# A change to a kernel

A Trainium2 kernel in raw Bass. Each change is traced through the code before it is run; then its result is given, and at the end why.

## The inputs

The reference program's inputs, by name, type and shape:

~~~text
x: float32 [8, 64, 256]
ctx_1024: float32 [8, 1024, 256]
mask_BxSxS2_ik1: int32 [8, 64, 1024]
L0_xattn_w_q: float32 [256, 256]
L0_xattn_w_k: float32 [256, 256]
L0_xattn_w_v: float32 [256, 256]
L0_xattn_w_o: float32 [256, 256]
L0_xattn_b_q: float32 [256]
L0_xattn_b_k: float32 [256]
L0_xattn_b_v: float32 [256]
L0_xattn_b_o: float32 [256]
L0_attn_log_dt: float32 [256, 1]
L0_attn_inv_w_real: float32 [256, 16]
L0_attn_w_imaginary: float32 [256, 16]
L0_attn_B: float32 [256, 16, 2]
L0_attn_P: float32 [1, 256, 16, 2]
L0_attn_C: float32 [256, 16, 2]
L0_attn_D: float32 [256]
L0_ffn_keys: float32 [16, 256]
L0_ffn_w1: float32 [16, 1024, 256]
L0_ffn_b1: float32 [16, 1024]
L0_ffn_w2: float32 [16, 256, 1024]
L0_ffn_b2: float32 [16, 256]
L0_ffn_rw: float32 [16, 256]
L0_ffn_rb: float32 [16]
L1_xattn_gamma: float32 [256]
L1_xattn_beta: float32 [256]
L1_attn_W_in: float32 [1024, 256]
L1_attn_W_out: float32 [256, 512]
L1_attn_W_sB: float32 [16, 512]
L1_attn_W_sC: float32 [16, 512]
L1_attn_W_sD1: float32 [128, 512]
L1_attn_W_sD2: float32 [512, 128]
L1_attn_conv_w: float32 [512, 1, 4]
L1_attn_conv_b: float32 [512]
L1_attn_A_param: float32 [512, 16]
L1_attn_D_param: float32 [512]
L1_ffn_gate_w: float32 [8, 256]
L1_ffn_wg: float32 [8, 128, 256]
L1_ffn_wu: float32 [8, 128, 256]
L1_ffn_wd: float32 [8, 256, 128]
L1_ffn_sg: float32 [128, 256]
L1_ffn_su: float32 [128, 256]
L1_ffn_sd: float32 [256, 128]
~~~

## The kernel

This version passes the check below. Parts that the changes do not touch are left out, as marked.

~~~python
from contextlib import ExitStack
import concourse.bass as bass
import numpy as np
from concourse import mybir
F32 = mybir.dt.float32
F32R = mybir.dt.float32r
I32 = mybir.dt.int32
ACT = mybir.ActivationFunctionType
ALU = mybir.AluOpType
AX = mybir.AxisListType
P = 128
B, S, D = 8, 64, 256
KEYS = 1024
TOK = B * S
TC = TOK // P
DC = D // P
KC = KEYS // P
HEADS, DH = 16, 16
# ... lines 19 to 21 left out
NSTATE, MODES = 16, 5
# ... lines 23 to 26 left out
DI, DISCR, KER = 512, 128, 4
CC = DI // P
# ... lines 29 to 31 left out
UNITS = FC
GS = 2
# ... lines 34 to 39 left out
def columns(widths):
    at, out = 0, {}
# ... lines 42 to 45 left out
FIRST, FIRST_W = columns([("wq", DC * 2 * D), ("bq", STACKS), ("wk", DC * D), ("bk", DC), ("wv", DC * D)])
TABLE, TABLE_W = columns([
# ... lines 48 to 50 left out
LATER, LATER_W = columns([
# ... lines 52 to 57 left out
def part(tile, layout, name):
    a, b = layout[name]
    return tile[:, a:b]
class Order:
    def __init__(self, eng, sem):
        self.eng, self.sem, self.count = eng, sem, 0
# ... lines 64 to 68 left out
    def step(self, ins):
        self.mark(ins)
        self.settle()
# ... lines 72 to 76 left out
def build(nc, d, out, upto="F"):
    ctx = ExitStack()
    with ctx:
        names = set()
        def sem(name):
            assert name not in names
            names.add(name)
            return ctx.enter_context(nc.semaphore(name))
# ... lines 85 to 87 left out
        def sb(region, name, shape, dt=F32):
            width = int(np.prod(shape[1:])) * 4
            at = place[region]
            place[region] = at + -(-width // 64) * 64
            assert place[region] <= ends[region], (name, region, place[region] - ends[region])
            return nc.alloc_sbuf_tensor_at(name, shape, dt, offset=at)
        first = sb("common", "first", [P, FIRST_W])
        table = sb("common", "table", [P, TABLE_W])
        later = sb("common", "later", [P, LATER_W])
        rows = sb("common", "rows", [P, ROWS_W])
        b2 = sb("common", "b2", [E0, D])
        X = sb("common", "X", [P, TC, D])
# ... lines 100 to 110 left out
        ident = part(table, TABLE, "ident")
        ones = part(table, TABLE, "ones")
        raw = [sb("stage", f"raw{k}", [P, EW]) for k in range(2)]
        place["stage"] = base + STAGE_AT
        ctx_hi, ctx_lo = [], []
        for k in range(2):
            ctx_hi.append(sb("stage", f"ctx_hi{k}", [P, DC, KEYS], F32R))
            ctx_lo.append(sb("stage", f"ctx_lo{k}", [P, DC, KEYS], F32R))
        top = place["phase"]
        ctx_raw = sb("phase", "ctx_raw", [P, DC, KEYS])
        w_kv = [[sb("phase", f"w_{n}_{part_of}", [P, DC, D], F32R) for part_of in ("hi", "lo")] for n in "kv"]
        k_stack = sb("phase", "k_stack", [P, STACKS, KEYS], F32R)
        V = sb("phase", "V", [P, KC, D])
        probs = [sb("phase", f"probs{k}", [P, KEYS]) for k in range(2)]
        probsT = [sb("phase", f"probsT{k}", [P, KC, PAIRS, P]) for k in range(DC)]
        q_part = [sb("phase", f"q_{n}", [P, STACKS, TOK], F32R) for n in ("hi", "lo")]
        q_stack = [sb("phase", f"q_stack_{n}", [P, STACKS, 4, S], F32R) for n in ("hi", "lo")]
        negmax_raw = [sb("phase", f"negmax_raw{k}", [P, 1]) for k in range(2)]
        negmax = [sb("phase", f"negmax{k}", [P, 1]) for k in range(2)]
        sums = [sb("phase", f"sums{k}", [P, PAIRS]) for k in range(DC)]
        inv_sums = [sb("phase", f"inv_sums{k}", [P, PAIRS]) for k in range(DC)]
        inv_diag = sb("phase", "inv_diag", [P, PAIRS, P])
        own = sb("phase", "own", [P, 4, S])
        attn = sb("phase", "attn", [P, DC, P])
        s4 = {n: sb("phase", "s4_" + n, [P, DC * NSTATE]) for n in ("wr", "wi", "ew")}
        s4v = sb("phase", "s4_v", [P, 7, DC * NSTATE])
        s4t = sb("phase", "s4_t", [P, DC * NSTATE])
        s4g = [sb("phase", f"s4_g{k}", [P, MODES, DC * NSTATE]) for k in range(6)]
        s4p = sb("phase", "s4_p", [P, 8, MODES * DC, NSTATE])
        s4s = sb("phase", "s4_s", [P, 14, MODES, DC])
        s4dt = sb("phase", "s4_dt", [P, DC])
        s4l = [sb("phase", f"s4_l{k}", [P, B, DC, MODES]) for k in range(2)]
        place["phase"] = top
        conv = [sb("phase", f"conv{k}", [P, DC, TOK]) for k in range(2)]
        w_hi, w_lo = [], []
        for k in range(2):
            w_hi.append(sb("phase", f"w_hi{k}", [P, EW], F32R))
            w_lo.append(sb("phase", f"w_lo{k}", [P, EW], F32R))
        x_hi = sb("phase", "x_hi", [P, DC, TOK], F32R)
        x_lo = sb("phase", "x_lo", [P, DC, TOK], F32R)
        h_full = [sb("phase", f"h_full{k}", [P, TOK]) for k in range(2)]
        h_hi = [sb("phase", f"h_hi{k}", [P, TOK], F32R) for k in range(4)]
        h_lo = [sb("phase", f"h_lo{k}", [P, TOK], F32R) for k in range(4)]
        logits = sb("phase", "logits", [P, TC, E0])
        squares = sb("phase", "squares", [P, D])
        sumsq = sb("phase", "sumsq", [P, TC])
        above = sb("phase", "above", [P, TC, E0, E0])
        tied = sb("phase", "tied", [P, TC, E0, E0])
        rank = sb("phase", "rank", [P, TC, E0])
        best = sb("phase", "best", [P, TC])
        gate = sb("phase", "gate", [P, TC, E0])
        gateT = sb("phase", "gateT", [E0, TC, P])
        place["phase"] = top
        place["stage"] = base + STAGE_AT
        mask = [sb("phase", f"mask{k}", [P, KEYS], I32) for k in range(2)]
        ctxT2, ctxN2 = [], []
        for p in range(TC):
            ctxT2.append(sb("phase" if p else "stage", f"ctxT2{p}", [P, 2, DC, KEYS]))
            ctxN2.append(sb("phase" if p else "stage", f"ctxN2{p}", [P, 2, KC, D]))
        probs2 = [sb("phase", f"probs2{k}", [P, KEYS]) for k in range(2)]
        probsT2 = sb("phase", "probsT2", [P, KC, P])
        mask += [sb("phase", f"mask{p}", [P, KEYS], I32) for p in range(2, TC)]
        place["phase"] = top
        place["stage"] = base + STAGE_AT
        Bbc = sb("phase", "Bbc", [P, NSTATE, TOK])
        Cbc = sb("phase", "Cbc", [P, NSTATE, TOK])
        a_pad = sb("phase", "a_pad", [P, CC, B, S + KER - 1])
        aT = sb("phase", "aT", [P, CC, TOK])
        gT = sb("phase", "gT", [P, CC, TOK])
# ... lines 180 to 189 stand in the diff
        wf = [sb("phase", f"wf{k}", [P, 3 * D]) for k in range(FB)]
        place["phase"] = top
        act_f = [sb("phase", f"act_f{k}", [P, TOK]) for k in range(FB)]
        hid_f = [sb("phase", f"hid_f{k}", [P, TOK]) for k in range(FB)]
        logits1 = sb("phase", "logits1", [P, TC, ROUTED1])
        above1 = sb("phase", "above1", [P, TC, ROUTED1, ROUTED1])
        tied1 = sb("phase", "tied1", [P, TC, ROUTED1, ROUTED1])
        rank1 = sb("phase", "rank1", [P, TC, ROUTED1])
        best1 = sb("phase", "best1", [P, TC])
        gate1 = sb("phase", "gate1", [P, TC, E1])
        banks = ctx.enter_context(nc.psum_tensor("banks", [P, 8, 512], F32))
        def pb(i):
            return banks[:, i, :] if isinstance(i, int) else banks[:, bass.ds(i, 1), :].rearrange("p a n -> p (a n)")
        def two(i):
            return banks[:, 2 * i:2 * i + 2, :].rearrange("p a n -> p (a n)")
        loaded = {n: sem("loaded_" + n) for n in ("x", "first", "table", "later", "rows", "b2")}
# ... lines 206 to 208 left out
        dve_step, pool_step, act_step = sem("dve_step"), sem("pool_step"), sem("act_step")
# ... lines 210 to 236 left out
        mixed_taken = sem("mixed_taken")
        expa_ready, pads_ready, ag_done, a_ready, g_ready = (sem(n) for n in ("expa_ready", "pads_ready", "ag_done", "a_ready", "g_ready"))
        conv1_ready, a_silu, bc_done, bc_ready = (sem(n) for n in ("conv1_ready", "a_silu", "bc_done", "bc_ready"))
        low_done, low_ready, step_done, abs_ready, soft_ready, drive_ready = (
            sem(n) for n in ("low_done", "low_ready", "step_done", "abs_ready", "soft_ready", "drive_ready"))
        soft_taken, relu_ready, inject_free = sem("soft_taken"), sem("relu_ready"), sem("inject_free")
# ... lines 243 to 248 stand in the diff
        gu_done, silu1_ready, hid_ready, down1_done, combined1 = (
            sem(n) for n in ("gu_done", "silu1_ready", "hid_ready", "down1_done", "combined1"))
        def piece_at(b, step, last=False):
            return 8 * b + (3 + step - (last and step > NEXT_KEYS_AT[0]))
        block = ctx.enter_context(nc.Block())
        @block.sync
        def _(sp):
            sp.dma_start(X[:], d["x"].rearrange("(c p) n -> p c n", p=P)).then_inc(loaded["x"], 16)
# ... lines 257 to 260 left out
            sp.dma_start(later[:], d["later"]).then_inc(loaded["later"], 16)
            sp.dma_start(b2[:], d["b2"]).then_inc(loaded["b2"], 16)
            with sp.Fori(0, B - 1) as n:
                sp.wait_ge(ctx_lo_ready, DC * n + DC)
                sp.dma_start(ctx_raw[:], d["ctxT"][bass.ds(n + 1, 1)].rearrange("a p c n -> p (a c) n")).then_inc(ctx_loaded, 16)
# ... lines 266 to 272 left out
            if upto >= "C":
                with sp.Fori(0, E0 // 2 - 1) as n:
                    for k in range(2):
                        sp.wait_ge(lo_done, 8 * n + 4 * (k + 1))
                        sp.dma_start(raw[k][:], d["w0"][bass.ds(2 * n + (2 + k), 1)].rearrange("a p n -> p (a n)"))\
                            .then_inc(raw_loaded[k], 16)
            if upto >= "D":
                for p in range(TC):
                    if p == 0:
                        sp.wait_ge(lo_done, 4 * E0)
                    elif p == 1:
                        sp.wait_ge(down_done, UNITS * (E0 - 1))
                    elif p == 2:
# ... lines 286 to 292 left out
            if upto >= "F":
# ... lines 294 to 296 left out
                with sp.Fori(0, E1 // FB - 1) as n:
                    for k in range(FB):
                        sp.wait_ge(down1_done, FB * n + (k + 1))
                        sp.dma_start(wf[k][:], d["w1"][bass.ds(FB * n + (FB + k), 1)].rearrange("a p n -> p (a n)"))\
                            .then_inc(wf_loaded[k], 16)
            sp.wait_ge(x_updated, "ABCDEF".index(upto) + 1)
            sp.dma_start(out.rearrange("(c p) n -> p c n", p=P), X[:]).then_inc(stored, 16)
            sp.wait_ge(stored, 16)
        @block.gpsimd
        def _(pool):
            order = Order(pool, pool_step)
            def rstd_of(k):
                pool.wait_ge(var_ready, k)
                nc.gpsimd.tensor_tensor(rstd[:], vareps[:], part(table, TABLE, "minus_half"), ALU.pow)\
# ... lines 311 to 332 left out
            def filter_taps():
# ... lines 334 to 344 left out
                pool.wait_ge(loaded["later"], 16)
# ... lines 346 to 454 left out
                nc.gpsimd.tensor_tensor(taps[:, 0, :], taps[:, 0, :], part(later, LATER, "D"), add).then_inc(taps_ready, 1)
            pool.wait_ge(loaded["table"], 16)
            rstd_of(1)
            for j, n in enumerate(("wk", "wv")):
                pool.wait_ge(w_hi_ready, j + 1)
                nc.gpsimd.tensor_tensor(w_kv[j][1][:], part(first, FIRST, n).rearrange("p (c n) -> p c n", c=DC),
                                        w_kv[j][0][:].bitcast(F32), ALU.subtract).then_inc(w_lo_ready, 1)
# ... lines 462 to 508 left out
            keys3 = part(later, LATER, "keys").rearrange("p (c e) -> p c e", c=DC)
            rw3 = part(later, LATER, "rw").rearrange("p (c e) -> p c e", c=DC)
            order.step(nc.gpsimd.tensor_tensor(key_sum[:], keys3, keys3, ALU.add))
            nc.gpsimd.tensor_tensor(key_sum[:], key_sum[:], rw3, ALU.add).then_inc(keys_ready, 1)
            order.step(nc.gpsimd.tensor_tensor(key_sq[:], keys3, keys3, ALU.mult))
            nc.gpsimd.tensor_scalar(key_sq[:], key_sq[:], -1.0, 0.0, ALU.mult, ALU.add).then_inc(keys_ready, 1)
# ... lines 515 to 520 left out
            def mask_term(p):
                pool.wait_ge(mask_loaded[p], 16)
                nc.gpsimd.tensor_scalar(mask[p][:].bitcast(F32), mask[p][:], 0, NEG * 16, ALU.is_equal, ALU.mult)\
                    .then_inc(maskneg_ready, 1)
            def rstd_of_pair(p):
                pool.wait_ge(var_ready, 4 + p + 1)
                nc.gpsimd.tensor_tensor(stat2[:, p, 3:4], stat2[:, p, 2:3], part(table, TABLE, "minus_half")[:, 0:1], ALU.pow)\
                    .then_inc(rstd_ready, 1)
            mask_term(0)
            mask_term(1)
            rstd_of(4)
            mask_term(2)
            mask_term(3)
            for p in range(TC):
                rstd_of_pair(p)
            if upto == "D":
# ... lines 537 to 543 stand in the diff
            rstd_of(5 + TC)
            def injected(m, first_chunk):
                for g in range(GROUPS):
                    if first_chunk:
                        pool.wait_ge(Bbc_ready, GS * (g + 1))
                    pool.wait_ge(drive_ready, 1 if first_chunk else CC)
                    if g >= 2 or not first_chunk:
                        pool.wait_ge(scanned, GROUPS * m + (g - 1))
                        pool.sem_inc(inject_free, 1)
                    nc.gpsimd.tensor_tensor(inject[g % 2][:], Bbc[:, GS * g:GS * (g + 1), :],
                                            over(drive_of(m), GS, 1), ALU.mult).then_inc(inject_ready, 1)
            def drive_of(m):
                return drive[:].rearrange("p c n -> p (c n)")[:, bass.ds(m * TOK, TOK)]
            injected(0, True)
            with pool.Fori(1, CC) as m:
# ... lines 559 to 563 left out
        def _(act):
            def transposed(k):
                act.wait_ge(xt_done, 2 * k - 1)
                nc.scalar.activation(xnT[:, 0, :], pb(0), ACT.Copy).then_inc(xt0_ready, 1)
            def context_high(b, k):
                act.wait_ge(ctx_loaded, 16 * b + 16)
                for c in range(DC):
                    nc.scalar.activation(ctx_hi[k][:, c, :], ctx_raw[:, c, :], ACT.Copy).then_inc(ctx_hi_ready, 1)
            def key_piece(piece, c, half):
                act.wait_ge(proj_done, piece)
                for g in range(2):
                    at = slice(64 * g, 64 * g + 64)
                    nc.scalar.activation(k_stack[at, DC * c + g, half * 512:(half + 1) * 512], pb(4)[at, :], ACT.Identity,
                                         bias=part(first, FIRST, "bk")[at, c:c + 1]).then_inc(k_hi_ready, 1)
            def batch(b, par, last):
                for i in range(8):
# ... lines 580 to 585 left out
                    elif not (isinstance(b, int) and b == 0):
                        second_half(b - 1, 7)
                    act.wait_ge(max_ready, 8 * b + (i + 1))
                    if i >= 2 or not (isinstance(b, int) and b == 0):
                        act.wait_ge(t_done, 16 * b + 2 * (i - 1))
                    nc.scalar.activation(probs[i % 2][:], two(i % 2), ACT.Exp, bias=negmax[i % 2][:], scale=0.25,
# ... lines 592 to 594 left out
            def second_half(b, i):
                c, j = divmod(i, PAIRS)
                act.wait_ge(t_done, 16 * b + 2 * i + 2)
                nc.scalar.activation(probsT[c][:, KC // 2:KC, j, :], pb(6).rearrange("p (k n) -> p k n", n=P),
                                     ACT.Copy).then_inc(pt1_ready, 1)
            act.wait_ge(loaded["first"], 16)
            for j, n in enumerate(("wk", "wv")):
                nc.scalar.activation(w_kv[j][0][:], part(first, FIRST, n).rearrange("p (c n) -> p c n", c=DC), ACT.Copy)\
# ... lines 603 to 611 left out
            act.wait_ge(loaded["later"], 16)
            nc.scalar.activation(s4dt[:], part(later, LATER, "log_dt"), ACT.Exp).then_inc(s4_exp, 1)
            nc.scalar.activation(s4["ew"][:], part(later, LATER, "inv_w"), ACT.Exp).then_inc(s4_exp, 1)
# ... lines 615 to 622 left out
            def split_high(e, half_e, k, q):
# ... lines 624 to 628 left out
                nc.scalar.activation(w_hi[k][:, cols], raw[k][:, cols], ACT.Copy).then_inc(hi_done, 1)
# ... lines 630 to 634 left out
            for c in range(DC):
                act.wait_ge(conv_ready, c + 1)
                nc.scalar.activation(conv[1][:, c, :], conv[0][:, c, :], ACT.Silu).then_inc(silu_ready, 1)
            if upto == "B":
                return
            def gelu(e, u):
                act.wait_ge(up_done, UNITS * e + (u + 1))
                if not (isinstance(e, int) and e == 0 and u < 2):
                    act.wait_ge(h_hi_ready, UNITS * e + (u - 1))
                    act.wait_ge(h_ready, UNITS * e + (u - 1))
                nc.scalar.activation(h_full[u % 2][:], pb(u % 2), ACT.Gelu,
                                     bias=part(later, LATER, "b1")[:, bass.ds(UNITS * e + u, 1)]).then_inc(gelu_done, 1)
            def pair_of_experts(n, is_first, is_last):
                for k in range(2):
                    e = 2 * n + k
                    for u in range(UNITS):
# ... lines 651 to 653 left out
                        if is_first and k == 0 and u == 5:
                            act.wait_ge(centred, 1)
                            nc.scalar.activation(gate[:], logits[:], ACT.Exp).then_inc(gate_exp, 1)
                        if is_first and k == 1 and u == 3:
                            act.wait_ge(gate_turned, 1)
                            nc.scalar.activation(gateT[:], pb(3)[0:E0, :].rearrange("e (t n) -> e t n", t=TC), ACT.Copy)\
# ... lines 660 to 663 left out
            nc.scalar.activation(x_hi[:], xnT[:], ACT.Copy).then_inc(xs_ready, 1)
# ... lines 665 to 677 left out
            def weights2(p):
                k = p % 2
                act.wait_ge(max2_ready, p + 1)
                nc.scalar.activation(probs2[k][:], probs2[k][:], ACT.Exp, bias=stat2[:, p, 0:1], scale=1.0 / 16,
                                     accum_out=stat2[:, p, 1:2]).then_inc(exp2_done, 1)
            def right_half(p):
# ... lines 684 to 686 left out
                nc.scalar.activation(probsT2[:, KC // 2:KC, :], pb(5).rearrange("p (k n) -> p k n", n=P), ACT.Copy)\
                    .then_inc(right2_ready, 1)
            weights2(0)
            weights2(1)
            for p in range(TC):
                right_half(p)
                if p + 2 < TC:
                    weights2(p + 2)
            if upto == "D":
                return
# ... lines 697 to 725 stand in the diff
                        for s in range(GS):
                            act.wait_ge(Bbc_done, GS * g + s + 1)
                            nc.scalar.activation(Bbc[:, GS * g + s, :], pb(s), ACT.Copy).then_inc(Bbc_ready, 1)
                    if g == 0:
                        act.wait_ge(drive_ready, m + 1)
                    if g >= 2 or not first_chunk:
                        act.wait_ge(scanned, GROUPS * m + (g - 1))
                    row = delta[:, m, :] if first_chunk else delta[:, bass.ds(m, 1), :].rearrange("p c n -> p (c n)")
                    for s in range(GS):
                        last = nc.scalar.activation(
                            decay[g % 2][:, s, :].rearrange("p (b s) -> p b s", b=B)[:, :, 1:S],
                            row.rearrange("p (b s) -> p b s", b=B)[:, :, 1:S], ACT.Copy,
                            scale=exp_a[:, bass.ds(NSTATE * m + (GS * g + s), 1)])
# ... lines 739 to 741 left out
            with act.Fori(1, CC) as m:
# ... lines 743 to 747 left out
            nc.scalar.activation(logits1[:], logits1[:], ACT.Exp).then_inc(gate1_exp, 1)
            def silu1(n):
                for k in range(FB):
                    act.wait_ge(gu_done, FB * n + (k + 1))
                    if not isinstance(n, int):
                        act.wait_ge(hid_ready, FB * n + (k - 2))
                    nc.scalar.activation(act_f[k][:], pb(2 * k), ACT.Silu).then_inc(silu1_ready, 1)
# ... lines 755 to 758 left out
        def _(dve):
            order = Order(dve, dve_step)
            def layer_norm(k):
                for t in range(TC):
                    last = nc.vector.bn_stats(stats[:, t, :], X[:, t, :])
                order.step(last)
                for t in range(TC):
                    last = nc.vector.bn_aggr(moments[:, t, :], stats[:, t, :])
                order.step(last)
                nc.vector.tensor_scalar_add(vareps[:], moments[:, :, 1], EPS).then_inc(var_ready, 1)
                dve.wait_ge(rstd_ready, k)
                for t in range(TC):
                    last = nc.vector.tensor_scalar(xn[:, t, :], X[:, t, :], moments[:, t, 0:1], rstd[:, t:t + 1],
                                                   ALU.subtract, ALU.mult)
# ... lines 773 to 781 left out
            nc.vector.tensor_tensor(X[:], X[:], over(part(rows, ROWS, "bo"), TC, 1), ALU.add).then_inc(tile_added, 1)
            bq, bk, bv = part(first, FIRST, "bq"), part(first, FIRST, "bk"), part(rows, ROWS, "bv")
            dve.wait_ge(loaded["first"], 16)
            for g in range(STACKS):
                dve.wait_ge(q_hi_ready, g + 1)
                nc.vector.scalar_tensor_tensor(q_part[1][:, g, :], pb(Q_BANKS[g]), bq[:, g:g + 1], q_part[0][:, g, :].bitcast(F32),
                                               ALU.add, ALU.subtract).then_inc(q_lo_ready, 1)
            def key_piece(k_piece, c, half):
                cols = slice(half * 512, (half + 1) * 512)
                for g in range(2):
                    at, to = slice(64 * g, 64 * g + 64), slice(64 - 64 * g, 128 - 64 * g)
# ... lines 793 to 813 left out
            def gather(b, par, c):
# ... lines 815 to 822 left out
                nc.vector.tensor_reduce(attn[:, c, par * S:(par + 1) * S], own[:].rearrange("p h s -> p s h"),
                                        AX.X, ALU.add).then_inc(attn_ready, 1)
# ... lines 825 to 829 left out
            def batch(b, par, last, tile=None):
                later_one = not (isinstance(b, int) and b == 0)
                for i in range(8):
# ... lines 833 to 845 left out
                    nc.vector.tensor_reduce(negmax_raw[i % 2][:], two(i % 2),
                                            AX.X, ALU.max, negate=True).then_inc(raw_max, 1)
# ... lines 848 to 884 left out
            for c in range(DC):
                order.step(nc.vector.tensor_scalar(conv[0][:, c, :], xnT[:, c, :], taps[:, 0, c:c + 1], None, ALU.mult))
                for l in range(1, B):
                    later_cols = conv[0][:, c, l * S:TOK]
                    ins = nc.vector.scalar_tensor_tensor(later_cols, xnT[:, c, 0:TOK - l * S], taps[:, l, c:c + 1],
# ... lines 890 to 911 left out
            def router():
# ... lines 913 to 922 left out
                nc.vector.tensor_tensor(logits[:], logits[:], over(best[:], E0, 2), ALU.subtract).then_inc(centred, 1)
            def router_end():
# ... lines 925 to 928 left out
                nc.vector.tensor_tensor(gate[:], gate[:], over(best[:], E0, 2), ALU.mult).then_inc(gate_ready, 1)
# ... lines 930 to 947 left out
            def pair_of_experts(n, is_first):
                for k in range(2):
                    e = 2 * n + k
                    for u in range(UNITS):
# ... lines 952 to 958 left out
                        if is_first and k == 1 and u == 6:
                            dve.wait_ge(bias_done, 1)
                            dve.wait_ge(combined, 1)
                            order.step(nc.vector.tensor_tensor(
                                X[:], X[:], banks[:, 2:4, :].rearrange("p a (t n) -> p (a t) n", n=D), ALU.add))
# ... lines 964 to 968 left out
            nc.vector.tensor_tensor(x_lo[:], xnT[:], x_hi[:].bitcast(F32), ALU.subtract).then_inc(xs_ready, 1)
# ... lines 970 to 980 left out
            def greatest(p):
# ... lines 982 to 986 left out
                order.step(nc.vector.tensor_tensor(probs2[k][:], two(k), mask[p][:].bitcast(F32), ALU.add))
                order.step(nc.vector.tensor_reduce(stat2[:, p, 0:1], probs2[k][:], AX.X, ALU.max))
                nc.vector.tensor_scalar(stat2[:, p, 0:1], stat2[:, p, 0:1], -1.0 / 16, None, ALU.mult).then_inc(max2_ready, 1)
# ... lines 990 to 994 left out
            def normalise(p):
                mixed = xn[:, p, :]
                dve.wait_ge(exp2_done, p + 1)
                order.step(nc.vector.reciprocal(stat2[:, p, 1:2], stat2[:, p, 1:2]))
                dve.wait_ge(mixed_done, p + 1)
                nc.vector.tensor_scalar(mixed, pb(6)[:, 0:D], stat2[:, p, 1:2], None, ALU.mult).then_inc(mixed_taken, 1)
                dve.wait_ge(mixed_taken, p + 1)
                order.step(nc.vector.bn_stats(stats[:, p, :], mixed))
                order.step(nc.vector.bn_aggr(moments[:, p, :], stats[:, p, :]))
                nc.vector.tensor_scalar_add(stat2[:, p, 2:3], moments[:, p, 1:2], EPS).then_inc(var_ready, 1)
                dve.wait_ge(rstd_ready, 4 + p + 1)
                order.step(nc.vector.tensor_scalar(mixed, mixed, moments[:, p, 0:1], stat2[:, p, 3:4],
                                                   ALU.subtract, ALU.mult))
                order.step(nc.vector.tensor_tensor(mixed, mixed, part(rows, ROWS, "gamma"), ALU.mult))
                order.step(nc.vector.tensor_tensor(mixed, mixed, part(rows, ROWS, "beta"), ALU.add))
                order.mark(nc.vector.tensor_tensor(X[:, p, :], X[:, p, :], mixed, ALU.add))
# ... lines 1011 to 1018 left out
            normalise(TC - 1)
            order.settle()
            dve.sem_inc(x_updated, 1)
            if upto == "D":
                return
            dve.wait_ge(x_updated, 4)
            layer_norm(5 + TC)
# ... lines 1026 to 1045 stand in the diff
                nc.vector.tensor_scalar(delta[:, m, :], pb(2 + m), bias, 0.0, ALU.add, ALU.max).then_inc(relu_ready, 1)
# ... lines 1047 to 1073 stand in the diff
                        for s in range(GS):
                            dve.wait_ge(Cbc_done, GS * g + s + 1)
                            nc.vector.tensor_copy(Cbc[:, GS * g + s, :], pb(6 + s)).then_inc(Cbc_ready, 1)
                    dve.wait_ge(decay_ready, GROUPS * m + (g + 1))
                    dve.wait_ge(inject_ready, GROUPS * m + (g + 1))
                    if g >= 2 or not first_chunk:
                        dve.wait_ge(shown_ready, GROUPS * m + (g - 1))
                    nc.vector.tensor_tensor_scan(hidden[g % 2][:].rearrange("p g n -> p (g n)"),
                                                 decay[g % 2][:].rearrange("p g n -> p (g n)"),
                                                 inject[g % 2][:].rearrange("p g n -> p (g n)"),
                                                 0.0, ALU.mult, ALU.add).then_inc(scanned, 1)
                    dve.wait_ge(scanned, GROUPS * m + (g + 1))
                    if first_chunk:
                        dve.wait_ge(Cbc_ready, GS * (g + 1))
                    if g >= 2 or not first_chunk:
                        dve.wait_ge(shown_used, GROUPS * m + (g - 1))
# ... lines 1090 to 1105 stand in the diff
            dve.wait_ge(x_updated, 5)
            layer_norm(6 + TC)
            transposed(6)
            dve.wait_ge(logits1_done, 1)
            raw_logits = pb(6)[:, 0:TC * ROUTED1].rearrange("p (t e) -> p t e", t=TC)
            order.step(nc.vector.tensor_reduce(best1[:], raw_logits, AX.X, ALU.max))
            nc.vector.tensor_tensor(logits1[:], raw_logits, over(best1[:], ROUTED1, 2), ALU.subtract).then_inc(centred1, 1)
            nc.vector.memset(gate1[:], 1.0).then_inc(gate1_ready, 1)
            def route():
                dve.wait_ge(gate1_exp, 1)
                order.step(nc.vector.tensor_reduce(best1[:], logits1[:], AX.X, ALU.add))
                order.step(nc.vector.reciprocal(best1[:], best1[:]))
                order.step(nc.vector.tensor_tensor(logits1[:], logits1[:], over(best1[:], ROUTED1, 2), ALU.mult))
                top(logits1[:], ROUTED1, "before1", TOP1, above1[:], tied1[:], rank1[:])
                dve.wait_ge(gate1_ready, 1)
                nc.vector.tensor_tensor(gate1[:, :, 0:ROUTED1], logits1[:], rank1[:], ALU.mult).then_inc(gate1_ready, 1)
                dve.wait_ge(gate1_ready, 2)
            def hidden1(n, k):
                dve.wait_ge(silu1_ready, FB * n + (k + 1))
                if not isinstance(n, int):
                    dve.wait_ge(down1_done, FB * n + (k - 2))
                nc.vector.tensor_tensor(hid_f[k][:], act_f[k][:], pb(2 * k + 1), ALU.mult).then_inc(hid_ready, 1)
            def combine1(n, k):
                dve.wait_ge(down1_done, FB * n + (k + 1))
                if not (isinstance(n, int) and k == 0):
                    dve.wait_ge(combined1, FB * n + k)
                for t in range(TC):
                    y = pb(6 + t // 2)[:, (t % 2) * D:(t % 2 + 1) * D]
                    last = nc.vector.scalar_tensor_tensor(X[:, t, :], y, gate1[:, t, bass.ds(FB * n + k, 1)], X[:, t, :],
                                                          ALU.mult, ALU.add)
                last.then_inc(combined1, 1)
            def three_experts(n):
                hidden1(n, 0)
                hidden1(n, 1)
                if isinstance(n, int):
# ... lines 1141 to 1151 left out
        def _(pe):
            def mm(o, lhsT, rhs, start, stop):
                return nc.tensor.matmul(o, lhsT, rhs, start=start, stop=stop)
            def weights(tile, layout, name, parts):
                return part(tile, layout, name).rearrange("p (c n) -> p c n", c=parts)
            def transpose_tokens(k):
                pe.wait_ge(xn_ready, k)
                for c in range(DC):
                    for t in range(TC):
                        last = nc.tensor.transpose(pb(c)[:, t * P:(t + 1) * P], xn[:, t, c * P:(c + 1) * P], ident)
# ... lines 1162 to 1165 left out
            wq = weights(first, FIRST, "wq", DC)
# ... lines 1167 to 1201 left out
            def weigh(b, c, q):
                pe.wait_ge(piece_taken, piece_at(b, VALUES_AT[q], isinstance(b, int) and b == B - 1))
                if q == 0:
# ... lines 1205 to 1209 left out
                    pick = weights(table, TABLE, "pick", 2)
# ... lines 1211 to 1224 left out
            def batch(b, par, last, tile=None):
                later_one = not (isinstance(b, int) and b == 0)
                for i in range(8):
# ... lines 1228 to 1239 left out
                    for half in range(2):
                        for n, q in enumerate(q_stack):
                            done = mm(pb(2 * (i % 2) + half), q[:, g, 2 * (i % 2):2 * (i % 2) + 2, :],
                                      k_stack[:, g, half * 512:(half + 1) * 512], n == 0, n == 1)
                    done.then_inc(scores_done, 1)
# ... lines 1245 to 1260 left out
            pe.wait_ge(loaded["later"], 16)
# ... lines 1262 to 1358 left out
            def score2(p):
# ... lines 1360 to 1363 left out
                for half in range(2):
                    for c in range(DC):
                        for b in range(2):
                            last = mm(pb(2 * k + half)[64 * b:64 * b + 64, :], xnT[:, c, p * P + S * b:p * P + S * (b + 1)],
                                      ctxT2[p][:, b, c, half * 512:(half + 1) * 512], c == 0, c == DC - 1)
                last.then_inc(scores2_done, 1)
            def turn2(p):
                pe.wait_ge(exp2_done, p + 1)
                for half in range(2):
                    if p:
                        pe.wait_ge(right2_ready if half else left2_ready, p)
                    for j in range(KC // 2):
                        kc = half * (KC // 2) + j
                        last = nc.tensor.transpose(pb(4 + half)[:, j * P:(j + 1) * P], probs2[p % 2][:, kc * P:(kc + 1) * P], ident)
                    last.then_inc(turned2, 1)
            def mix2(p):
# ... lines 1380 to 1384 left out
                for kc in range(KC):
                    for b in range(2):
                        last = mm(pb(6)[64 * b:64 * b + 64, 0:D], probsT2[:, kc, S * b:S * (b + 1)], ctxN2[p][:, b, kc, :],
# ... lines 1388 to 1403 left out
            w_in = weights(later, LATER, "w_in", DC)
            for g in range(2):
                for m in range(CC):
                    if g:
                        pe.wait_ge(a_ready, m + 1)
                    for c in range(DC):
# ... lines 1410 to 1433 stand in the diff
                    last = mm(pb(m + 2), ident, shown[g % 2][:, s, :], g == 0 and s == 0, g == GROUPS - 1 and s == GS - 1)
                last.then_inc(shown_used, 1)
# ... lines 1436 to 1460 stand in the diff
            pe.wait_ge(xt0_ready, 6)
            pe.wait_ge(xt1_ready, 6)
            gate_w = weights(later, LATER, "gate_w", DC)
            for t in range(TC):
                for c in range(DC):
                    last = mm(pb(6)[:, t * ROUTED1:(t + 1) * ROUTED1], xnT[:, c, t * P:(t + 1) * P], gate_w[:, c, :],
                              c == 0, c == DC - 1)
            last.then_inc(logits1_done, 1)
            def gate_up(n, k):
                pe.wait_ge(wf_loaded[k], 16 * n + 16)
                if not isinstance(n, int):
                    pe.wait_ge(hid_ready, FB * n + (k - 2))
                for g in range(2):
                    for c in range(DC):
                        last = mm(pb(2 * k + g), wf[k][:, (g * DC + c) * P:(g * DC + c + 1) * P], xnT[:, c, :], c == 0, c == DC - 1)
                last.then_inc(gu_done, 1)
            def down1(n, k):
                pe.wait_ge(hid_ready, FB * n + (k + 1))
                if isinstance(n, int) and k == 0:
# ... lines 1480 to 1482 left out
                for t in range(TC):
                    last = mm(pb(6 + t // 2)[:, (t % 2) * D:(t % 2 + 1) * D], hid_f[k][:, t * P:(t + 1) * P],
# ... lines 1485 to 1496 left out
def _tables():
# ... lines 1498 to 1502 left out
    put("ident", np.eye(P))
    pick = p[None, None, :64] // DH == 2 * np.arange(2)[None, :, None] + p[:, None, None] // S
    put("pick", pick)
# ... lines 1506 to 1520 left out
    put("ones", np.ones(P))
# ... lines 1522 to 1576 left out
~~~

## The check

Each version is built for the chip and then run in the instruction-level simulator with its race detector on. The run must end, and the outputs must be finite and agree with the reference within bounds. A version can fail by a data race, a semaphore race, a deadlock, NaN or inf, wrong values, a read of memory that it has not written, or a refusal by the build. The simulator fills memory that was never written with NaN and refuses most reads of bytes that still belong to an earlier tile.

## Change 1, to the kernel above

~~~diff
--- before.py
+++ after.py
@@ -180,10 +180,12 @@
         delta = sb("phase", "delta", [P, CC, TOK])
         drive = sb("phase", "drive", [P, CC, TOK])
         hidden = [sb("phase", f"hidden{k}", [P, GS, TOK]) for k in range(2)]
-        acc = sb("phase", "acc", [P, TOK])
-        bcT = sb("stage", "bcT", [P, TOK])
+        gated_sum = sb("phase", "gated_sum", [P, TOK])
+        bc_hi = sb("stage", "bc_hi", [P, TOK], F32R)
+        bc_lo = sb("stage", "bc_lo", [P, TOK], F32R)
+        one_hot = sb("stage", "one_hot", [P, P], F32R)
         lowT = sb("stage", "lowT", [P, TOK])
-        soft = [sb("stage", f"soft{k}", [P, TOK]) for k in range(2)]
+        acc = lowT
         decay = [sb("stage", f"decay{k}", [P, GS, TOK]) for k in range(2)]
         inject = [sb("stage", f"inject{k}", [P, GS, TOK]) for k in range(2)]
         shown = [sb("stage", f"shown{k}", [P, GS, TOK]) for k in range(2)]
@@ -243,6 +245,8 @@
         Bbc_done, Bbc_ready, Cbc_done, Cbc_ready = (sem(n) for n in ("Bbc_done", "Bbc_ready", "Cbc_done", "Cbc_ready"))
         decay_ready, inject_ready, scanned, shown_ready, shown_used, y_ready, gated_ready = (
             sem(n) for n in ("decay_ready", "inject_ready", "scanned", "shown_ready", "shown_used", "y_ready", "gated_ready"))
+        bc_hi_ready, one_hot_ready, first_tap, exp_soft, projected = (
+            sem(n) for n in ("bc_hi_ready", "one_hot_ready", "first_tap", "exp_soft", "projected"))
         out1_done = sem("out1_done")
         wf_loaded = [sem(f"wf_loaded{k}") for k in range(FB)]
         logits1_done, centred1, gate1_exp, gate1_ready = (sem(n) for n in ("logits1_done", "centred1", "gate1_exp", "gate1_ready"))
@@ -537,7 +541,8 @@
                 return
             pool.wait_ge(x_updated, 4)
             nc.gpsimd.memset(a_pad[:, :, :, 0:KER - 1], 0.0).then_inc(pads_ready, 1)
-            nc.gpsimd.memset(bcT[:], 0.0).then_inc(pads_ready, 1)
+            nc.gpsimd.memset(bc_hi[:], 0.0).then_inc(pads_ready, 1)
+            nc.gpsimd.memset(bc_lo[:], 0.0).then_inc(pads_ready, 1)
             for k in range(2):
                 last = nc.gpsimd.memset(decay[k][:].rearrange("p g (b s) -> p (g b) s", s=S)[:, :, 0:1], 0.0)
             last.then_inc(pads_ready, 1)
@@ -697,29 +702,33 @@
             act.wait_ge(loaded["later"], 16)
             nc.scalar.activation(exp_a[:], part(later, LATER, "a_param"), ACT.Exp, scale=-1.0).then_inc(expa_ready, 1)
             transposed(5)
-            act.wait_ge(pads_ready, 3)
+            act.wait_ge(pads_ready, 4)
+            conv_w = part(later, LATER, "conv_w").rearrange("p (c k) -> p c k", c=CC)
             for m in range(CC):
                 act.wait_ge(ag_done, m + 1)
+                nc.scalar.activation(hidden[m // 2][:, m % 2, :], pb(2 + m), ACT.Identity, scale=conv_w[:, m, KER - 1:KER],
+                                     bias=part(later, LATER, "conv_b")[:, m:m + 1]).then_inc(first_tap, 1)
                 nc.scalar.activation(a_pad[:, m, :, KER - 1:], pb(2 + m).rearrange("p (b s) -> p b s", b=B), ACT.Copy)\
                     .then_inc(a_ready, 1)
+            nc.scalar.activation(one_hot[:], ident, ACT.Copy).then_inc(one_hot_ready, 1)
             for m in range(CC):
                 act.wait_ge(conv1_ready, m + 1)
-                nc.scalar.activation(aT[:, m, :], hidden[0][:, m % 2, :], ACT.Silu,
-                                     bias=part(later, LATER, "conv_b")[:, m:m + 1]).then_inc(a_silu, 1)
+                nc.scalar.activation(aT[:, m, :], hidden[m // 2][:, m % 2, :], ACT.Silu).then_inc(a_silu, 1)
                 act.wait_ge(ag_done, CC + m + 1)
                 nc.scalar.activation(gT[:, m, :], pb(2 + m), ACT.Silu).then_inc(g_ready, 1)
             act.wait_ge(low_done, 1)
             nc.scalar.activation(lowT[:], pb(7), ACT.Copy).then_inc(low_ready, 1)
+            act.wait_ge(bc_done, 1)
+            nc.scalar.activation(bc_hi[0:2 * NSTATE, :], pb(6)[0:2 * NSTATE, :], ACT.Copy).then_inc(bc_hi_ready, 1)
             for m in range(CC):
                 act.wait_ge(relu_ready, m + 1)
-                if m >= 2:
-                    act.wait_ge(soft_taken, m - 1)
-                nc.scalar.activation(soft[m % 2][:], pb(2 + m), ACT.Abs, bias=part(later, LATER, "d_param")[:, m:m + 1])\
+                nc.scalar.activation(drive[:, m, :], pb(2 + m), ACT.Abs, bias=part(later, LATER, "d_param")[:, m:m + 1])\
                     .then_inc(abs_ready, 1)
                 act.wait_ge(abs_ready, m + 1)
-                nc.scalar.activation(soft[m % 2][:], soft[m % 2][:], ACT.Exp, scale=-1.0).then_inc(act_step, 1)
-                act.wait_ge(act_step, m + 1)
-                nc.scalar.activation(soft[m % 2][:], soft[m % 2][:], ACT.Ln, bias=ones[:, 0:1]).then_inc(soft_ready, 1)
+                nc.scalar.activation(drive[:, m, :], drive[:, m, :], ACT.Exp, scale=-1.0).then_inc(exp_soft, 1)
+            act.wait_ge(exp_soft, CC)
+            for m in range(CC):
+                nc.scalar.activation(drive[:, m, :], drive[:, m, :], ACT.Ln, bias=ones[:, 0:1]).then_inc(soft_ready, 1)
             def decays(m, first_chunk):
                 for g in range(GROUPS):
                     if first_chunk:
@@ -1026,20 +1035,19 @@
             transposed(5)
             conv_w = part(later, LATER, "conv_w").rearrange("p (c k) -> p c k", c=CC)
             for m in range(CC):
+                dve.wait_ge(first_tap, m + 1)
                 dve.wait_ge(a_ready, m + 1)
-                if m >= 2:
-                    dve.wait_ge(a_silu, m - 1)
-                y = hidden[0][:, m % 2, :].rearrange("p (b s) -> p b s", b=B)
-                order.step(nc.vector.tensor_scalar(y, a_pad[:, m, :, 0:S], conv_w[:, m, 0:1], None, ALU.mult))
-                for k in range(1, KER):
+                y = hidden[m // 2][:, m % 2, :].rearrange("p (b s) -> p b s", b=B)
+                for k in range(KER - 1):
                     ins = nc.vector.scalar_tensor_tensor(y, a_pad[:, m, :, k:k + S], conv_w[:, m, k:k + 1], y, ALU.mult, ALU.add)
-                    if k < KER - 1:
+                    if k < KER - 2:
                         order.step(ins)
                     else:
                         ins.then_inc(conv1_ready, 1)
             d_param = part(later, LATER, "d_param")
-            dve.wait_ge(bc_done, 1)
-            nc.vector.tensor_copy(bcT[0:2 * NSTATE, :], pb(6)[0:2 * NSTATE, :]).then_inc(bc_ready, 1)
+            dve.wait_ge(bc_hi_ready, 1)
+            nc.vector.tensor_tensor(bc_lo[0:2 * NSTATE, :], pb(6)[0:2 * NSTATE, :], bc_hi[0:2 * NSTATE, :].bitcast(F32),
+                                    ALU.subtract).then_inc(bc_ready, 1)
             def step_parts(m):
                 dve.wait_ge(step_done, m + 1)
                 bias = d_param[:, m:m + 1]
@@ -1047,27 +1055,26 @@
             def step_end(m):
                 dve.wait_ge(soft_ready, m + 1)
                 dve.wait_ge(relu_ready, m + 1)
-                nc.vector.tensor_tensor(delta[:, m, :], delta[:, m, :], soft[m % 2][:], ALU.add).then_inc(soft_taken, 1)
+                nc.vector.tensor_tensor(delta[:, m, :], delta[:, m, :], drive[:, m, :], ALU.add).then_inc(soft_taken, 1)
                 dve.wait_ge(soft_taken, m + 1)
                 dve.wait_ge(a_silu, m + 1)
                 nc.vector.tensor_tensor(drive[:, m, :], delta[:, m, :], aT[:, m, :], ALU.mult).then_inc(drive_ready, 1)
-            step_parts(0)
             for m in range(CC):
-                if m + 1 < CC:
-                    step_parts(m + 1)
+                step_parts(m)
+            for m in range(CC):
                 step_end(m)
             def chunk(tile, m):
                 return tile[:, m, :] if isinstance(m, int) else tile[:, bass.ds(m, 1), :].rearrange("p c n -> p (c n)")
-            def gated(m):
+            def gated(m, last=False):
                 dve.wait_ge(y_ready, m + 1)
-                if not isinstance(m, int):
-                    dve.wait_ge(gated_ready, 2 * m)
-                elif m:
+                if not isinstance(m, int) or m:
                     dve.wait_ge(gated_ready, 2 * m)
                 nc.vector.scalar_tensor_tensor(acc[:], chunk(aT, m), d_param[:, bass.ds(m, 1)], pb(m + 2),
                                                ALU.mult, ALU.add).then_inc(gated_ready, 1)
                 dve.wait_ge(gated_ready, 2 * m + 1)
-                nc.vector.tensor_tensor(chunk(gT, m), acc[:], chunk(gT, m), ALU.mult).then_inc(gated_ready, 1)
+                if last:
+                    dve.wait_ge(projected, CC)
+                nc.vector.tensor_tensor(gated_sum[:], acc[:], chunk(gT, m), ALU.mult).then_inc(gated_ready, 1)
             def states(m, first_chunk):
                 for g in range(GROUPS):
                     if first_chunk:
@@ -1090,16 +1097,16 @@
                     nc.vector.tensor_tensor(shown[g % 2][:], hidden[g % 2][:], Cbc[:, GS * g:GS * (g + 1), :], ALU.mult)\
                         .then_inc(shown_ready, 1)
                     if g == 2 and not first_chunk:
+                        dve.wait_ge(projected, m)
                         gated(m - 1)
             dve.wait_ge(g_ready, CC)
             states(0, True)
             with dve.Fori(1, CC) as m:
                 states(m, False)
-            gated(CC - 1)
+            gated(CC - 1, True)
             for h in range(2):
                 dve.wait_ge(out1_done, h + 1)
-                last = nc.vector.tensor_tensor(X[:, 2 * h:2 * h + 2, :], X[:, 2 * h:2 * h + 2, :],
-                                               pb(6 + h).rearrange("p (t n) -> p t n", t=2), ALU.add)
+                last = nc.vector.tensor_copy(X[:, 2 * h:2 * h + 2, :], pb(6 + h).rearrange("p (t n) -> p t n", t=2))
             last.then_inc(x_updated, 1)
             if upto == "E":
                 return
@@ -1410,24 +1417,28 @@
                         last = mm(pb(2 + m), w_in[:, c, g * DI + m * P:g * DI + (m + 1) * P], xnT[:, c, :], c == 0, c == DC - 1)
                     last.then_inc(ag_done, 1)
             w_sd1, w_sbc = weights(later, LATER, "w_sd1", CC), weights(later, LATER, "w_sbc", CC)
-            for o, w, done in ((pb(7), w_sd1, low_done), (pb(6)[0:2 * NSTATE, :], w_sbc, bc_done)):
-                for m in range(CC):
-                    pe.wait_ge(a_silu, m + 1)
-                    last = mm(o, w[:, m, :], aT[:, m, :], m == 0, m == CC - 1)
-                last.then_inc(done, 1)
+            for m in range(CC):
+                pe.wait_ge(a_silu, m + 1)
+                low_last = mm(pb(7), w_sd1[:, m, :], aT[:, m, :], m == 0, m == CC - 1)
+                bc_last = mm(pb(6)[0:2 * NSTATE, :], w_sbc[:, m, :], aT[:, m, :], m == 0, m == CC - 1)
+            low_last.then_inc(low_done, 1)
+            bc_last.then_inc(bc_done, 1)
             pe.wait_ge(low_ready, 1)
             w_sd2 = part(later, LATER, "w_sd2")
             for m in range(CC):
                 pe.wait_ge(g_ready, m + 1)
                 mm(pb(2 + m), w_sd2[:, m * P:(m + 1) * P], lowT[:], True, True).then_inc(step_done, 1)
             pe.wait_ge(bc_ready, 1)
+            pe.wait_ge(one_hot_ready, 1)
             def broadcast(g):
                 for row, at, done, ready in ((0, 0, Bbc_done, Bbc_ready), (NSTATE, 6, Cbc_done, Cbc_ready)):
                     for s in range(GS):
                         if g:
                             pe.wait_ge(ready, GS * (g - 1) + s + 1)
                         r = row + GS * g + s
-                        mm(pb(at + s), ident[:, r:r + 1].broadcast_to([P, P]), bcT[:], True, True).then_inc(done, 1)
+                        pick = one_hot[:, r:r + 1].broadcast_to([P, P])
+                        mm(pb(at + s), pick, bc_hi[:], True, False)
+                        mm(pb(at + s), pick, bc_lo[:], False, True).then_inc(done, 1)
             def sum_states(m, g):
                 pe.wait_ge(shown_ready, GROUPS * m + (g + 1))
                 for s in range(GS):
@@ -1436,25 +1447,31 @@
                 if g == GROUPS - 1:
                     pe.wait_ge(shown_used, GROUPS * (m + 1))
                     pe.sem_inc(y_ready, 1)
-            pe.wait_ge(abs_ready, CC)
-            pe.wait_ge(drive_ready, CC)
+            w_out = weights(later, LATER, "w_out", CC).rearrange("p c n -> p (c n)")
+            def project_out1(m, last):
+                pe.wait_ge(gated_ready, 2 * m + 2)
+                for t in range(TC):
+                    done = mm(pb(6 + t // 2)[:, (t % 2) * D:(t % 2 + 1) * D], gated_sum[:, t * P:(t + 1) * P],
+                              w_out[:, bass.ds(m * D, D)], False, last)
+                    if last and t % 2:
+                        done.then_inc(out1_done, 1)
+                done.then_inc(projected, 1) if not last else None
             broadcast(0)
             broadcast(1)
             for g in range(GROUPS):
                 if g + 2 < GROUPS:
                     broadcast(g + 2)
                 sum_states(0, g)
+            pe.wait_ge(Cbc_ready, NSTATE)
+            for t in range(TC):
+                last = mm(pb(6 + t // 2)[:, (t % 2) * D:(t % 2 + 1) * D], ident, X[:, t, :], t % 2 == 0, False)
+            last.then_inc(projected, 1)
             with pe.Fori(1, CC) as m:
                 for g in range(GROUPS):
                     sum_states(m, g)
-            w_out = weights(later, LATER, "w_out", CC)
-            for t in range(TC):
-                for m in range(CC):
-                    pe.wait_ge(gated_ready, 2 * m + 2)
-                    last = mm(pb(6 + t // 2)[:, (t % 2) * D:(t % 2 + 1) * D], gT[:, m, t * P:(t + 1) * P], w_out[:, m, :],
-                              m == 0, m == CC - 1)
-                if t % 2:
-                    last.then_inc(out1_done, 1)
+                    if g == 3:
+                        project_out1(m - 1, False)
+            project_out1(CC - 1, True)
             if upto == "E":
                 return
             transpose_tokens(6)
~~~

### Trace

1. Hunks in order.
- Buffers: `acc` becomes an alias of `lowT`; `gated_sum` takes its old place. `bcT` and the two `soft` tiles go; `bc_hi`, `bc_lo`, `one_hot` (F32R) come.
- Five semaphores are added.
- Pool: two memsets replace one, so `pads_ready` ends at 4.
- ACT: first conv tap with bias into `hidden[m // 2][:, m % 2, :]`, `one_hot`, `bc_hi`; softplus pieces now live in `drive`.
- DVE: three remaining taps, `bc_lo`, all `step_parts` before all `step_end`; `gated` writes `gated_sum`; X is copied from banks 6 and 7.
- PE: low and bc groups interleaved; broadcast is a hi/lo pair; waits on `abs_ready` and `drive_ready` removed; X is seeded into banks 6/7, chunks 0 to 2 are projected inside the loop and the last one after it.

2. Space. TOK = 512, so a [P, TOK] tile takes 2048 bytes. The altered part of stage was bcT 2048 + lowT 2048 + soft 4096 = 8192. It is now 2048 + 2048 + 512 + 2048 = 6656. Phase is unchanged. Space shrinks.

3. Pads. Pool increments `pads_ready` for a_pad, bc_hi, bc_lo and the last decay memset: 4. ACT waits for 4 before its first tap. DVE writes `bc_lo` only after `bc_hi_ready`, which ACT gives after that wait, so both memsets are ordered before their partial overwrites. Rows 32 to 127 stay 0, so no NaN enters the 128-row contraction. The memsets have F32R outputs; the Trainium skill does not say that this is refused, and it leaves some doubt.

4. Conv. ACT computes w[3]*a + b from bank 2+m into hidden: m = 0,1 use hidden[0] rows 0,1; m = 2,3 use hidden[1]. Four distinct rows. DVE adds k = 0,1,2 from `a_pad[:, m, :, k:k + S]`, with `order.step` after k = 0,1 and `conv1_ready` at k = 2. Sum and bias equal the old formula, with Silu afterwards. PE's second pass rewrites bank 2+m after `a_ready >= m+1`; is the first-tap read finished? ACT's queue is strict FIFO and the a_pad copy behind it gives `a_ready`; the kernel elsewhere lets the last of several same-engine instructions signal. DVE itself waits on `first_tap` and `a_ready`.

5. Reuse of hidden by the scan. The first scan follows four `step_end` calls, the last of which waits `a_silu >= 4`, so all Silu reads are over.

6. Low and bc. Banks 7 and 6 hold separate open groups, so neither start flag clears the other's bits. ACT copies bank 7 after `low_done`, then bank 6 after `bc_done`. DVE reads bank 6 after `bc_hi_ready`, so the two readers do not collide. The subtraction has one PSUM and one SBUF input, both legal. PE waits `bc_ready` before broadcast, which covers both reads of bank 6; `low_ready` covers bank 7.

7. One-hot. ACT copies `ident`; the table load is reached through Pool's `loaded["table"]` wait and `pads_ready`. PE waits `one_hot_ready`. Column r, up to 31, picks row r. Both operands of the two matmuls are F32R; hi starts, lo stops with the increment, so `Bbc_done` still counts one per row.

8. Softplus in drive. For m = 0..3: DVE relu reads bank 2+m, ACT waits `relu_ready`, then writes abs to `drive[:, m, :]`; exp waits `abs_ready`; Ln waits `exp_soft >= 4`. DVE step_end waits `soft_ready >= m+1`, adds to delta, waits `soft_taken`, then overwrites drive. Each write follows the read before it. Could DVE and ACT wait on each other? All relus precede the first soft wait, so ACT always gets its inputs. `act_step` loses these increments; its wait in the printed block goes too.

9. Removed PE waits. Broadcast writes banks 0, 1, 6, 7, none read by abs. Bank 2 is first written by `sum_states(0, 0)`, after `shown_ready >= 1`; DVE reached that after all four soft waits and relu waits. Banks 3 to 5 follow the same way. Pool's chunk 0 waits `drive_ready >= 1`, and drive chunk 0 is final then. ACT's decays wait `drive_ready >= m+1` before reading delta. Nothing depended on the removed lines.

10. Broadcast progress. At PE iteration g, `broadcast(g + 2)` needs the C copy of group g+1, hence DVE's `shown` of group g, hence `shown_used >= g-1`. PE has issued sums 0..g-1 by then. There is no cycle.

11. Seeding. PE waits `Cbc_ready >= 16`, so every copy out of banks 6/7 is over (8 groups of 2). For t = 0, start clears bank 6's bits and writes columns 0-255; t = 1 has start False onto cleared bits in 256-511, so it overwrites, as the Trainium skill's PSUM page states of `first_mm` over the 2 KiB zero region. Bank 7 likewise with t = 2, 3. X was last written in stage D, before the layer norm whose `xn_ready` PE consumed. `projected` becomes 1.

12. Loop counts. m = 1: DVE at g = 2 waits `projected >= 1`, gated(0) waits `y_ready >= 1`, and gives gated_ready 1 and 2. PE after sum g = 3 waits gated_ready 2, projects chunk 0, projected 2. m = 2: DVE waits 2, which protects gated_sum from the running projection; gated_ready 4; projected 3. m = 3: waits 3, gated_ready 6, projected 4. Final: gated(3, True) waits y_ready 4, gated_ready 6 then 7, projected 4; PE waits 8. All targets are reached.

13. Is there a cycle between DVE g = 3 and PE g = 3? PE's sum g = 3 needs shown group 3, which DVE issues after gated(m-1); that needs only the previous chunk's y_ready and an earlier projection. DVE's shown at g = 4 needs `shown_used >= 8m+3`, given by sum g = 2. The projection wait is therefore satisfiable.

14. Projection banks. Start is False throughout, so chunks add to X. Sum matmuls use banks 2 to 5, so their start flags leave 6/7 alone. `w_out[:, bass.ds(m * D, D)]` starts at 0, 256, 512, 768 over 1024 columns. Output is 128 tokens by 256. `out1_done` comes at t = 1 and t = 3; DVE copies bank 6 while PE may write bank 7, distinct banks. The X overwrite follows PE's seed reads through that same semaphore. The copy yields X plus the projection.

15. Alias acc = lowT. PE's last read of lowT ends with step_done 4, which DVE waited on in `step_parts(3)`. ACT wrote it earlier still. DVE's first acc write is in chunk 1. Consecutive acc uses are held by `gated_ready` 2m and 2m+1.

16. Weighing. No race, bad count or wrong formula emerged. The residual doubts are build rules for F32R memsets and the zero-step F32R stationary operand, and names or uses in unprinted lines. The riskiest new access is the accumulation into banks 6/7, where `pe.wait_ge(Cbc_ready, NSTATE)` orders the seeding after the copies out and the start flag at even t clears the bits; gated_sum's reuse is closed by `dve.wait_ge(projected, m)` and, for the last chunk, by `dve.wait_ge(projected, CC)`. The forecast is a pass.

Verdict before the run: it passes the check (chance of passing: 77 in 100).

### Result

The version was refused by the build.

~~~text
AssertionError: memset: ap has dtype dt.float32r, which MEMSET cannot write (the compiler back end fails NEFF generation with NCC_IXCG864, an ISA check); memset a float32 bitcast of the access pattern instead, ap.bitcast(dt.float32), which fills it with the constant's float32 bits (a float32r matmul truncates the low 12 mantissa bits of whatever the tile holds)
  line 1591, in kernel: build(nc, drams, out)
  line 309, in build: @block.gpsimd
  line 544, in _: nc.gpsimd.memset(bc_hi[:], 0.0).then_inc(pads_ready, 1)
~~~

## Why change 1 failed

Another version passed the same check. Against the failing version:

~~~diff
--- before.py
+++ after.py
@@ -541,8 +541,8 @@
                 return
             pool.wait_ge(x_updated, 4)
             nc.gpsimd.memset(a_pad[:, :, :, 0:KER - 1], 0.0).then_inc(pads_ready, 1)
-            nc.gpsimd.memset(bc_hi[:], 0.0).then_inc(pads_ready, 1)
-            nc.gpsimd.memset(bc_lo[:], 0.0).then_inc(pads_ready, 1)
+            nc.gpsimd.memset(bc_hi[:].bitcast(F32), 0.0).then_inc(pads_ready, 1)
+            nc.gpsimd.memset(bc_lo[:].bitcast(F32), 0.0).then_inc(pads_ready, 1)
             for k in range(2):
                 last = nc.gpsimd.memset(decay[k][:].rearrange("p g (b s) -> p (g b) s", s=S)[:, :, 0:1], 0.0)
             last.then_inc(pads_ready, 1)
@@ -1452,7 +1452,7 @@
                 pe.wait_ge(gated_ready, 2 * m + 2)
                 for t in range(TC):
                     done = mm(pb(6 + t // 2)[:, (t % 2) * D:(t % 2 + 1) * D], gated_sum[:, t * P:(t + 1) * P],
-                              w_out[:, bass.ds(m * D, D)], False, last)
+                              w_out[:, bass.ds(m * D, D)], False, last and t % 2 == 1)
                     if last and t % 2:
                         done.then_inc(out1_done, 1)
                 done.then_inc(projected, 1) if not last else None
~~~

The message names the first of two added Pool lines: `nc.gpsimd.memset(bc_hi[:], 0.0)`. `bc_hi` is allocated as `sb("stage", "bc_hi", [P, TOK], F32R)`, so `bc_hi[:]` reaches the builder with dtype float32r, and MEMSET cannot write that dtype. The assertion fires while the Pool block is being traced, before any program exists. The next line, `nc.gpsimd.memset(bc_lo[:], 0.0)`, has the same operand dtype and would meet the same assertion (not run).

The deciding rule comes from the message. The old line was `nc.gpsimd.memset(bcT[:], 0.0)` on a tile with the default F32, which is why the passing kernel met no such check. Splitting the tile into F32R halves carried the memset over without its legality.

The repair writes `bc_hi[:].bitcast(F32)` and `bc_lo[:].bitcast(F32)`. This cures the cause: the instruction now has a dtype that it may write, the bytes are the same, and the bits of 0.0 have nothing for a float32r matmul to truncate. Rows 0 to 31 are still overwritten later by the ACT copy and the DVE subtraction through F32R outputs.

The passing version differs in one more place: the stop argument in `project_out1` goes from `last` to `last and t % 2 == 1`. The message does not concern that line, because the build stopped in the Pool block. No run shown tells whether the old stop argument would have failed the check. The Trainium skill's PSUM page says that `last_mm` has no observable effect on hardware.

On a chip. The build refuses this version, so no program exists and nothing reaches a chip.

The trace in hindsight. Step 3 stood on the right lines and let them go: "The memsets have F32R outputs; the Trainium skill does not say that this is refused, and it leaves some doubt." It closed on that, and step 16 carried the doubt forward without weighing it as a likely refusal.

The printed code gave warning signs. The old memset target was F32. In the printed lines of the kernel before the change, every write to an F32R tile is an `activation` or a tensor operation, and none is a memset, so memset on F32R was an untried pairing. The code also bitcasts F32R tiles when DVE or Pool reads them as plain floats, as in `w_kv[j][0][:].bitcast(F32)`. These signs do not prove the rule, but they call for treating the pairing as the main risk.

Step 4 closes the first-tap read partly on "the kernel elsewhere lets the last of several same-engine instructions signal", which is precedent and not proof. Step 14 checks only the start flag of the projection and passes over the stop argument `last`, which marks the t = 0 and t = 2 matmuls as the end although t = 1 and t = 3 still follow in the same banks; the passing version changed that argument. The space sums of step 2 (8192 and 6656 bytes) recount correctly.

To carry over. When a change turns an F32 tile into F32R, check each instruction that writes it, memset included, for whether that instruction can write float32r. A memset of such a tile is refused as it stands; `.bitcast(F32)` on the access pattern, as the message puts it, cures it.
